# A change to a kernel

A Trainium2 kernel in raw Bass for eight cores. Each change is traced through the code before it is run; then its result is given, and at the end why.

## The inputs

The reference program's inputs, by name, type and shape, before any split over the cores:

~~~text
dense_ctx: float32 [512, 16]
ids: int32 [512, 64]
tbl_0: float32 [12500, 16]
tbl_1: float32 [1000, 16]
tbl_2: float32 [1000, 16]
tbl_3: float32 [125000, 16]
tbl_4: float32 [12500, 16]
tbl_5: float32 [1250, 16]
tbl_6: float32 [12500, 16]
tbl_7: float32 [125000, 16]
tbl_8: float32 [1000, 16]
tbl_9: float32 [1250, 16]
tbl_10: float32 [125000, 16]
tbl_11: float32 [12500, 16]
tbl_12: float32 [1250, 16]
tbl_13: float32 [125000, 16]
tbl_14: float32 [1250, 16]
tbl_15: float32 [1000, 16]
tbl_16: float32 [1250, 16]
tbl_17: float32 [1250, 16]
tbl_18: float32 [12500, 16]
tbl_19: float32 [1000, 16]
tbl_20: float32 [12500, 16]
tbl_21: float32 [12500, 16]
tbl_22: float32 [12500, 16]
tbl_23: float32 [125000, 16]
tbl_24: float32 [1250, 16]
tbl_25: float32 [12500, 16]
tbl_26: float32 [125000, 16]
tbl_27: float32 [1000, 16]
tbl_28: float32 [1250, 16]
tbl_29: float32 [1000, 16]
tbl_30: float32 [125000, 16]
tbl_31: float32 [1250, 16]
tbl_32: float32 [125000, 16]
tbl_33: float32 [12500, 16]
tbl_34: float32 [125000, 16]
tbl_35: float32 [1000, 16]
tbl_36: float32 [1250, 16]
tbl_37: float32 [1000, 16]
tbl_38: float32 [12500, 16]
tbl_39: float32 [12500, 16]
tbl_40: float32 [1250, 16]
tbl_41: float32 [125000, 16]
tbl_42: float32 [125000, 16]
tbl_43: float32 [12500, 16]
tbl_44: float32 [1250, 16]
tbl_45: float32 [1000, 16]
tbl_46: float32 [12500, 16]
tbl_47: float32 [125000, 16]
tbl_48: float32 [12500, 16]
tbl_49: float32 [1000, 16]
tbl_50: float32 [125000, 16]
tbl_51: float32 [12500, 16]
tbl_52: float32 [12500, 16]
tbl_53: float32 [1000, 16]
tbl_54: float32 [12500, 16]
tbl_55: float32 [1250, 16]
tbl_56: float32 [1000, 16]
tbl_57: float32 [1000, 16]
tbl_58: float32 [1000, 16]
tbl_59: float32 [1250, 16]
tbl_60: float32 [12500, 16]
tbl_61: float32 [1250, 16]
tbl_62: float32 [1250, 16]
tbl_63: float32 [1000, 16]
W_top1: float32 [400, 512]
b_top1: float32 [512]
W_top2: float32 [512, 256]
b_top2: float32 [256]
W_top3: float32 [256, 1]
L0_rec_W0: float32 [4096, 128]
L0_rec_W1: float32 [8192, 128]
L0_rec_W2: float32 [8192, 128]
~~~

## The kernel

This version passes the check below. Parts that the changes do not touch are left out, as marked.

~~~python
from contextlib import ExitStack
import numpy as np
import concourse.bass as bass
from concourse import mybir
ALU = mybir.AluOpType
ACT = mybir.ActivationFunctionType
AX = mybir.AxisListType
F32 = mybir.dt.float32
F32R = mybir.dt.float32r
I32 = mybir.dt.int32
CORES = 8
P = 128
B = 512
S = B // CORES
F = 64
D = 16
N = 128
TS = P // D
TILES = S // TS
H1, H2 = 512, 256
BLOCK = 32
FG = F + 1
GROUPS = [[0], [1], [2, 3], [4, 5], [6, 7]]
NG = len(GROUPS)
GROUP_OF = {t: g for g, tiles in enumerate(GROUPS) for t in tiles}
WIDE = max(len(tiles) for tiles in GROUPS) * P
WIDTH = [len(tiles) * P for tiles in GROUPS]
LOOKUPS = [len(tiles) * TS // 2 for tiles in GROUPS]
LOOKUP0 = [sum(LOOKUPS[:g]) for g in range(NG)]
TURN = 4
NT0 = BLOCK // 2 + 1
WARMUP = 7
TURN_LEAD = 2
TURNED = [1, 2, 3, 4, 8, 12, 16]
ZBUFS = 12
POOL_PRODUCTS = [[] for _ in GROUPS]
Z_INDEX = {}
for g in range(NG):
    for n in range(NT0):
        Z_INDEX[g, n] = sum((n in POOL_PRODUCTS[g]) == (m in POOL_PRODUCTS[h]) for h, m in Z_INDEX)
POOL_Z = [sum(len(POOL_PRODUCTS[h]) for h in range(g)) for g in range(NG + 1)]
DVE_Z = [g * NT0 - POOL_Z[g] for g in range(NG + 1)]
QUAD = 4
QUADS = F // QUAD
SLOTS = TILES * QUADS
YBANKS = 5
TMPS = 6
ROLES = [
    "DDFPPDPVPDPVDPDP",
    "FPDPDPDPPDPVDPVD",
    "FDPDPVPDPDPDPDPD",
    "FDPDPVPDPDPDPDPD",
    "FDPDPVPDPDPDPDPD",
    "FDPDPVPDPDPDVDVD",
    "FDPDPVPDPDPDVDVD",
    "FPDPDPVPVDVVDDDD",
]
ROLE = "".join(ROLES)
FIRST_D = [t * QUADS + ROLES[t].index("D") for t in range(TILES)]
ADD_LAG = 3
CHUNKS = 8
CH = F // CHUNKS
AHEAD = 3
WHOLE_QUADS = 11
EARLY = -1
HIGH_AT = [-1, 0, 1, 3, 4, 6, 8, 9]
LOW_AT = [1, 3, 16, 18, 20, 7, 9, 11]
HIGH_ORDER = sorted(range(CHUNKS), key=lambda c: HIGH_AT[c])
LOW_ORDER = sorted(range(CHUNKS), key=lambda c: LOW_AT[c])
HIGH0_AFTER = 0
BASE_AT = [None, 2, 11]
W0_SUM_AT, W0_SUM_SLOT = 10, 6
def spread(g, head, tail):
    first, last = GROUPS[g - 1][0] * QUADS + head, (GROUPS[g - 1][-1] + 1) * QUADS - tail
    return [first + j * (last - first) // (STEPS - 1) for j in range(STEPS)]
L0_LAG = 5
STEPS = NT0 + L0_LAG
HEAD = [None, 4, -3, 5, 0]
TAIL = [None, 5, 5, 5, 5]
STEP_SLOT = [None] + [spread(g, HEAD[g], TAIL[g]) for g in range(1, NG)]
POOL_LEAD = 2
POOL_PRODUCTS_AT = {}
# ... lines 83 to 85 left out
HALVES = 5
HALVES_SLOT = [None] + [GROUPS[g][0] * QUADS - HALVES for g in range(1, NG)]
XT_AT = [None, 3, -2, 5, 0]
XT_SLOT = [None] + [GROUPS[g - 1][0] * QUADS + XT_AT[g] for g in range(1, NG)]
FOLD_FROM = [5] * (TILES - 1) + [3]
H1_SLOT = [10] * (TILES - 1) + [8]
G_SLOT = [15] * (TILES - 1) + [12]
BD_SLOT = [12] * (TILES - 2) + [2, 2]
SH = S // 2
LIN1_BANK = [None, 3, 4, 0]
G_LAST_BANK = [1, 2]
NARROW = SLOTS - 2
L2_AT = 123
L2_SECOND = F // 2
COLS = P // SH
LATE_LOOKUPS = [(2, k) for k in range(LOOKUPS[2])]
LOOKUP_FROM = {3: 6, 4: 32}
LOOKUP_STEP = 2
LOOKUP_SLOT = {}
# ... lines 105 to 107 left out
EARLY_LOOKUPS = [(g, k) for g in range(2) for k in range(LOOKUPS[g])]
def acc_ops():
    ops = [(k, 0, k) for k in range(SLOTS) if ROLE[k] == "D"]
    ops += [(v_slot(k), 1, k) for k in range(SLOTS) if ROLE[k] == "V"]
    return [k for _, _, k in sorted(ops)]
def v_slot(k):
    t = k // QUADS
    return min(k + (ADD_LAG if t < TILES - 1 else 1), (t + 1) * QUADS - 1)
ACC_INDEX = {k: e for e, k in enumerate(acc_ops())}
ACT_QUADS = [k for k in range(SLOTS) if ROLE[k] != "D"]
ACT_INDEX = {k: e for e, k in enumerate(ACT_QUADS)}
SECOND = [t * QUADS + ROLES[t].index("P") for t in range(TILES)]
POOL_QUADS = [k for k in range(SLOTS) if ROLE[k] == "P" and k not in SECOND]
CHAIN = {k: sum(m // QUADS == k // QUADS and m < k for m in POOL_QUADS) % 2 ^ (k // QUADS == TILES - 1) for k in POOL_QUADS}
CHAIN_INDEX = {k: sum(m < k and CHAIN[m] == CHAIN[k] for m in POOL_QUADS) for k in POOL_QUADS}
TMP_QUADS = [k for k in range(SLOTS) if ROLE[k] in "PV" and k not in SECOND]
TMP_INDEX = {k: e for e, k in enumerate(TMP_QUADS)}
CHUNKS_AT = {}
# ... lines 126 to 128 left out
TOP_SLOT, TOP_STEP = 101, 3
def accs_through(slot):
    return sum((v_slot(k) if ROLE[k] == "V" else k) <= slot for k in ACC_INDEX)
def accs_by(t):
    return sum(k < t * QUADS for k in ACC_INDEX)
def adds_by(t, chain):
    return sum(k < t * QUADS and CHAIN[k] == chain for k in POOL_QUADS)
def acts_by(t):
    return sum(k < t * QUADS for k in ACT_QUADS)
def tower(nc, tables, ids, mask, mask2, eye, eye2, eye4, w0a, w0b, w1, w2, dense, wt1, wt1d, bt1, wt2, bt2, wt3, y):
    with ExitStack() as ctx:
        def sb(name, shape, dt=F32):
            return ctx.enter_context(nc.sbuf_tensor(name, shape, dt))
        def psum(name, shape):
            return ctx.enter_context(nc.psum_tensor(name, shape, F32))
        def sem(name):
            return ctx.enter_context(nc.semaphore(name))
# ... lines 146 to 157 left out
        w0 = sb("w0", [P, NT0, N])
# ... lines 159 to 165 left out
        select = sb("select", [P, 2, P])
        xs = sb("xs", [P, TILES, F])
# ... lines 168 to 171 left out
        acc_d = sb("acc_d", [P, 2, QUAD * N])
        acc_p = sb("acc_p", [P, 2, 2, QUAD * N])
# ... lines 174 to 184 left out
        yq = psum("yq", [P, YBANKS, QUAD * N])
# ... lines 186 to 191 left out
        warmup_ready = sem("warmup_ready")
        ones_ready = sem("ones_ready")
        looked_up = [sem(f"looked_up{g}") for g in range(NG)]
        ident_in = sem("ident_in")
        masks_in = sem("masks_in")
        w0_in = [sem("w0_in0"), sem("w0_in1"), sem("w0_in2")]
        w0_sum = [sem("w0_sum0"), sem("w0_sum1"), sem("w0_sum2"), sem("w0_sum3")]
        w1_in = [sem(f"w1_in{c}") for c in range(CHUNKS)]
        w1_hi_ready = sem("w1_hi_ready")
        w1_lo_ready = sem("w1_lo_ready")
        w2_in = sem("w2_in")
        top_in = sem("top_in")
        select_ready = sem("select_ready")
        selected = sem("selected")
# ... lines 206 to 226 left out
        acc_half = sem("acc_half")
        pool_add = [sem("pool_add0"), sem("pool_add1")]
        fold = sem("fold")
# ... lines 230 to 246 left out
        w0b_sb = gbuf[:].rearrange("p i s -> p (i s)")[:, 0:(NT0 - 2) * N].rearrange("p (t n) -> p t n", n=N)
# ... lines 248 to 250 left out
        wt2_sb, wt3_sb, hid1, hid2, h2part = (
            z_flat[:, a:b].rearrange("p (k f) -> p k f", f=f) for a, b, f in
            ((0, 1024, H2), (1024, 1152, P), (1152, 1408, S), (1408, 1536, P), (1536, 1792, N)))
        wt3_sb, hid2 = wt3_sb[:, 0, :], hid2[:, 0, :]
        bt2_sb = z_flat[0:1, 1792:1792 + H2]
        W0_PARTS = [(1, 6), (6, 11), (11, NT0 - 1)]
        W0_SUMS = [(0, 1, 6), (1, 6, 11), (2, 13, NT0 - 1), (2, 11, 13)]
        l0acc, xt, xt0 = l0bank[:, 0:WIDE], l0bank[:, WIDE:], yq[:, YBANKS - 1, 0:F]
        xa_out, xb_out = gx[:, 0:WIDE], small[:, 512 - WIDE:]
        xa_first, xb_first = [gx[:, 0:F], small[:, 0:F]], [yq[:, 1, 0:F], yq[:, 2, 0:F]]
        select_a, select_b = select[:, 0, :], select[:, 1, :]
        g_halves = [gx[:, 0:TS // 2 * FG], small[:, 512 - TS // 2 * FG:]]
        l2_out = [l0bank[:, 0:N], l0bank[:, N:2 * N]]
# ... lines 264 to 274 left out
        TOP_LOADED = 16 * (len(large_loads) + len(small_loads))
        block = ctx.enter_context(nc.Block())
        def raw_cols(g, rows):
            k = LOOKUP0[g]
            return raw[rows, k:k + LOOKUPS[g], :].rearrange("p k d -> p (k d)")
        def base_pieces(g):
            half, buf = WIDTH[g] // 2, g % 2
            pieces = []
            for h in range(2):
                cols, r0 = slice(h * half, (h + 1) * half), h * F
                pieces += [(xa[0:F, buf, cols], raw_cols(g, slice(r0, r0 + F))),
                           (xb[0:F, buf, cols], raw_cols(g, slice(r0, r0 + F))),
                           (xa[F:P, buf, cols], raw_cols(g, slice(r0, r0 + F))),
                           (xb[F:F + BLOCK, buf, cols], raw_cols(g, slice(r0 + BLOCK, r0 + F))),
                           (xb[F + BLOCK:P, buf, cols], raw_cols(g, slice(r0, r0 + BLOCK)))]
            return pieces
        def wait_product(engine, g, n):
            if n in POOL_PRODUCTS[g]:
                engine.wait_ge(z_pool, Z_INDEX[g, n] + 1)
            else:
                engine.wait_ge(z_ready, Z_INDEX[g, n] + 1)
        def make_product(engine, nc_engine, g, n, done):
            a, b = (0, TURN) if n == NT0 - 1 else (n // TURN, n % TURN)
            cols, zi = slice(0, WIDTH[g]), g * NT0 + n
            if n > 0 or g > 0:
                engine.wait_ge(turned, g * len(TURNED) + sum(m <= n for m in TURNED))
            if zi >= ZBUFS:
                engine.wait_ge(z_used, zi - ZBUFS + 1)
            in_a = xa_turned[:, a - 1, cols] if a else xa[:, g % 2, cols]
            in_b = xb_turned[:, b - 1, cols] if b else xb[:, g % 2, cols]
            nc_engine.tensor_tensor(z[:, zi % ZBUFS, cols], in_a, in_b, ALU.mult).then_inc(done, 1)
        def wait_base(engine, g):
            if g == 0:
                engine.wait_ge(base_act, 2)
                engine.wait_ge(base_dve, 2)
            elif g == 1:
                engine.wait_ge(base1_act, 2)
            elif g == 2:
                engine.wait_ge(base2_act, 2)
            else:
                engine.wait_ge(base_in[g], 16 * 10)
        def every_other_pair(ap, odd):
            return ap.rearrange("p (a b m) n -> p a b (m n)", b=2, m=2)[:, :, odd, :]
        def quads(sl):
            return sl.rearrange("p (m n) -> p m n", n=N)
        @block.sync
        def _(sp):
            sp.dma_start(ids_sb[:], ids).then_inc(ids_in, 16)
            for part, (a, b) in enumerate(W0_PARTS):
                if part == 2:
                    sp.wait_ge(lookups_issued, 1)
                first, last = (0 if part == 0 else a), (NT0 if b == NT0 - 1 else b)
                sp.dma_start(w0[:, first:last, :], w0a[:, first:last, :]).then_inc(w0_in[part], 16)
                sp.dma_start(w0b_sb[:, a - 1:b - 1, :], w0b[:, a - 1:b - 1, :]).then_inc(w0_in[part], 16)
                if part == 0:
                    sp.dma_start(ident[:], eye).then_inc(ident_in, 16)
            for c in range(CHUNKS):
                if c >= AHEAD:
                    sp.wait_ge(w1_in[c - AHEAD], 16)
                sp.dma_start(stage[c], w1[:, c * CH:(c + 1) * CH, :]).then_inc(w1_in[c], 16)
                if c == 0:
                    sp.dma_start(half_mask[0:F, :], mask[0:F, 0:TS // 2]).then_inc(masks_in, 16)
                    sp.dma_start(half_mask[F:P, :], mask2[F:P, :]).then_inc(masks_in, 16)
            def bring_base(g):
                sp.wait_ge(looked_up[g], 16 * LOOKUPS[g])
                sp.wait_ge(z_ready, DVE_Z[g - 1])
                if POOL_Z[g - 1] > 0:
                    sp.wait_ge(z_pool, POOL_Z[g - 1])
                sp.wait_ge(xt_ready, g - 1)
                for out, in_ in base_pieces(g):
                    sp.dma_start(out, in_).then_inc(base_in[g], 16)
            sp.wait_ge(y_ready, WHOLE_QUADS)
            sp.wait_ge(w1_hi_ready, CHUNKS)
            sp.wait_ge(w1_lo_ready, len(LOW_ORDER))
            bring_base(3)
            for e in range(2 * CHUNKS):
                if e == W2_LATE:
                    bring_base(4)
                c = e // 2 * CH
                sp.wait_ge(y_ready, W2_SLOT + e * W2_STEP)
                sp.dma_start(every_other_pair(w2_sb[:, c:c + CH, :], e % 2), every_other_pair(w2[:, c:c + CH, :], e % 2)).then_inc(w2_in, 16)
            sp.wait_ge(z_used, NG * NT0)
            for out, in_ in small_loads:
                sp.dma_start(out, in_).then_inc(top_in, 16)
            for e, (out, in_) in enumerate(large_loads):
                sp.wait_ge(y_ready, TOP_SLOT + e * TOP_STEP)
                sp.dma_start(out, in_).then_inc(top_in, 16)
            sp.wait_ge(y_in_sbuf, 1)
            sp.dma_start(y, y_sb[:]).then_inc(y_out, 16)
            sp.wait_ge(y_out, 16)
        @block.gpsimd
        def _(pool):
            def lookup(g, k):
                col = LOOKUP0[g] + k
                nc.gpsimd.indirect_dma_start(out=raw[:, col, :], out_offset=None, in_=tables,
                                             in_offset=bass.IndirectOffsetOnAxis(ap=idx[:, col:col + 1], axis=0)
                                             ).then_inc(looked_up[g], 16)
            def block_diagonal(t):
                g = GROUP_OF[t]
                pool.wait_ge(xs_ready, g + 1)
                pool.wait_ge(xs_hi_ready, g + 1)
                if t == GROUPS[g][0]:
                    tiles = slice(t, t + len(GROUPS[g]))
                    nc.gpsimd.tensor_tensor(xs_lo[:, tiles, :], xs[:, tiles, :], xs_hi[:, tiles, :].bitcast(F32),
                                            ALU.subtract).then_inc(xs_lo_ready, 1)
                if t >= 2:
                    pool.wait_ge(g_ready, 2 * (t - 1))
                pool.wait_ge(xs_lo_ready, g + 1)
                for out, in_ in ((bd_hi, xs_hi), (bd_lo, xs_lo)):
                    nc.gpsimd.tensor_tensor(out[:, t % 2, :, 0:F], in_[:, t:t + 1, :].bitcast(F32).to_broadcast([P, TS // 2, F]),
                                            half_mask[:].unsqueeze(2).to_broadcast([P, TS // 2, F]), ALU.mult).then_inc(bd_ready, 1)
            def add(k):
                t = k // QUADS
                chain = CHAIN[k]
                pool.wait_ge(act_quad, ACT_INDEX[k] + 1)
                if CHAIN_INDEX[k] > 0:
                    pool.wait_ge(pool_add[chain], 16 * CHAIN_INDEX[k])
                nc.gpsimd.dma_start(acc_p[:, t % 2, chain, :], tmp[:, TMP_INDEX[k] % TMPS, :], accum_op=ALU.add
                                    ).then_inc(pool_add[chain], 16)
            pool.wait_ge(ids_in, 16)
            nc.gpsimd.tensor_tensor(idx[:], ids_sb[:, 0:S // 2], ids_sb[:, S // 2:].to_broadcast([P, S // 2]), ALU.add).then_inc(idx_ready, 1)
            pool.wait_ge(idx_ready, 1)
            for n, (g, k) in enumerate(EARLY_LOOKUPS):
                if n == LOOKUPS[0]:
                    nc.gpsimd.memset(y_sb[:], 0.0).then_inc(lookups_issued, 1)
                lookup(g, k)
            pool.wait_ge(z_used, NT0)
            for g, k in LATE_LOOKUPS:
                lookup(g, k)
            pool.wait_ge(masks_in, 16 * 2)
            for out, op in ((bd_hi, ALU.mult), (bd_lo, ALU.subtract)):
                both = half_mask[:].unsqueeze(1).to_broadcast([P, 2, TS // 2])
                nc.gpsimd.tensor_tensor(out[:, :, :, F], both, both, op).then_inc(bd_ready, 1)
            for s in range(SLOTS):
                if s % QUADS == BD_SLOT[s // QUADS]:
                    block_diagonal(s // QUADS)
                for g, n in POOL_PRODUCTS_AT.get(s, ()):
                    if n == POOL_PRODUCTS[g][0]:
                        wait_base(pool, g)
                    make_product(pool, nc.gpsimd, g, n, z_pool)
                for g, k in LOOKUP_SLOT.get(s, ()):
                    lookup(g, k)
                if s in CHAIN:
                    add(s)
            for g in range(NG):
                pool.wait_ge(looked_up[g], 16 * LOOKUPS[g])
        @block.scalar
        def _(act):
            def copy(out, in_, done):
                nc.scalar.activation(out, in_, ACT.Copy).then_inc(done, 1)
            def w1_high(c):
                act.wait_ge(w1_in[c], 16)
                copy(w1_hi[:, c * CH * N:(c + 1) * CH * N], stage[c].rearrange("p i n -> p (i n)"), w1_hi_ready)
            def high(g):
                act.wait_ge(z_used, (g + 1) * NT0)
                if g >= 2:
                    act.wait_ge(y_ready, (GROUPS[g - 2][-1] + 1) * QUADS)
                copy(h0_hi[:, g % 2, 0:WIDTH[g]], l0acc[:, 0:WIDTH[g]], h0_hi_ready)
            def x_out(g):
                act.wait_ge(xt_ready, g + 1)
                n = len(GROUPS[g])
                tiles, x = slice(GROUPS[g][0], GROUPS[g][0] + n), (xt[:, 0:n * F] if g > 0 else xt0).rearrange("p (t i) -> p t i", i=F)
                copy(xs[:, tiles, :], x, xs_ready)
                act.wait_ge(xs_ready, g + 1)
                copy(xs_hi[:, tiles, :], xs[:, tiles, :], xs_hi_ready)
            def scale(k):
                t, q = k // QUADS, k % QUADS
                if ROLE[k] == "F" or k == SECOND[t]:
                    act.wait_ge(xs_ready, GROUP_OF[t] + 1)
                    if t >= 2:
                        act.wait_ge(fold, 4 * (t - 2) + 2)
                    out = acc_p[:, t % 2, 0 if ROLE[k] == "F" else 1, :]
                else:
                    m = TMP_INDEX[k]
                    if m >= TMPS:
                        before = TMP_QUADS[m - TMPS]
                        if ROLE[before] == "P":
                            act.wait_ge(pool_add[CHAIN[before]], 16 * (CHAIN_INDEX[before] + 1))
                        else:
                            act.wait_ge(acc_half, 2 * ACC_INDEX[before] + 2)
                    out = tmp[:, m % TMPS, :]
                act.wait_ge(y_ready, k + 1)
                for m in range(QUAD):
                    i = q * QUAD + m
                    ins = nc.scalar.activation(out[:, m * N:(m + 1) * N], yq[:, k % YBANKS, m * N:(m + 1) * N], ACT.Copy,
                                               scale=xs[:, t, i:i + 1])
                ins.then_inc(act_quad, 1)
            def g_out(t):
                act.wait_ge(g_ready, 2 * (t + 1))
                for half in range(2):
                    s0 = t * TS + half * TS // 2
                    copy(gbuf[:, :, s0:s0 + TS // 2].rearrange("p i s -> p s i"), g_halves[half].rearrange("p (s i) -> p s i", i=FG),
                         g_taken)
            def g_out_last(first, last):
                s0 = (TILES - 1) * TS
                copy(gbuf[:, first:last, s0:s0 + TS // 2].rearrange("p i s -> p s i"),
                     g_last[0].rearrange("p (s i) -> p s i", i=FG)[:, :, first:last], g_taken)
            def h1_high(t):
                act.wait_ge(fold, 4 * t + 4)
                if t >= 2:
                    act.wait_ge(g_ready, 2 * (t - 1))
                copy(h1_hi[:, t % 2, :], h1[:, t % 2, :], h1_hi_ready)
            def rows_out(g, done):
                cols = slice(0, WIDTH[g])
                act.wait_ge(selected, 4 * g + 3)
                copy(xa[:, g % 2, cols], xa_out[:, cols], done)
                act.wait_ge(selected, 4 * g + 4)
                copy(xb[:, g % 2, cols], xb_out[:, cols], done)
            act.wait_ge(ident_in, 16)
# ... lines 484 to 490 left out
            for h in range(2):
                act.wait_ge(selected, 1 + h)
                copy(xa[:, 0, h * F:(h + 1) * F], xa_first[h], base_act)
            x_out(0)
            for e, c in enumerate(HIGH_ORDER):
                if e == HIGH0_AFTER:
                    act.wait_ge(z_used, NT0)
                    copy(h0_whole[:], l0acc[:, 0:P], h0_whole_ready)
                    high(0)
# ... lines 500 to 526 left out
            copy(h2part[:, 0, :], l2_out[0], h2part_ready)
            act.wait_ge(g_ready, 2 * TILES)
            g_out_last(0, L2_SECOND)
            g_out_last(L2_SECOND, FG)
            act.wait_ge(l2_ready, 2)
            copy(h2part[:, 1, :], l2_out[1], h2part_ready)
            act.wait_ge(top_in, TOP_LOADED)
            for m in range(0, H1 // P, 2):
                act.wait_ge(lin1, m + 1)
                nc.scalar.activation(hid1[:, m, :], lin1_out[m], ACT.Relu, bias=bt1_sb[:, m:m + 1]).then_inc(hid1_act, 1)
        @block.vector
        def _(dve):
            def w0_add(e):
                part, a, b = W0_SUMS[e]
                dve.wait_ge(w0_in[part], 32)
                nc.vector.tensor_tensor(w0[:, a:b, :], w0[:, a:b, :], w0b_sb[:, a - 1:b - 1, :], ALU.add).then_inc(w0_sum[e], 1)
            def w1_low(c):
                cols = slice(c * CH * N, (c + 1) * CH * N)
                dve.wait_ge(w1_hi_ready, HIGH_ORDER.index(c) + 1)
                nc.vector.tensor_tensor(w1_lo[:, cols], stage[c].rearrange("p i n -> p (i n)"), w1_hi[:, cols].bitcast(F32),
                                        ALU.subtract).then_inc(w1_lo_ready, 1)
            def turn(g, n):
                cols = slice(0, WIDTH[g])
                if n < TURN:
                    out, in_, by = xb_turned[:, n - 1, cols], xb[:, g % 2, cols], n
                elif n == NT0 - 1:
                    out, in_, by = xb_turned[:, TURN - 1, cols], xb[:, g % 2, cols], n
                else:
                    out, in_, by = xa_turned[:, n // TURN - 1, cols], xa[:, g % 2, cols], -n
                nc.vector.stream_shuffle(out, in_, [(u + by) % BLOCK for u in range(BLOCK)]).then_inc(turned, 1)
            def product(g, n):
                if n == 0:
                    wait_base(dve, g)
                    if g >= 1 and POOL_Z[g] > 0:
                        dve.wait_ge(z_pool, POOL_Z[g])
                    for first in range(1, TURN_LEAD):
                        turn(g, first)
                if n not in POOL_PRODUCTS[g]:
                    make_product(dve, nc.vector, g, n, z_ready)
                if n + TURN_LEAD in TURNED:
                    turn(g, n + TURN_LEAD)
            def low(g):
                cols = slice(0, WIDTH[g])
                dve.wait_ge(h0_hi_ready, g + 1)
                nc.vector.tensor_tensor(h0_lo[:, g % 2, cols], l0acc[:, cols], h0_hi[:, g % 2, cols].bitcast(F32),
                                        ALU.subtract).then_inc(h0_lo_ready, 1)
                first = GROUPS[g][0] * TS
                nc.vector.tensor_reduce(h0sum[:, first:first + WIDTH[g] // D], l0acc[:, cols].rearrange("p (s d) -> p s d", d=D),
                                        AX.X, ALU.add).then_inc(h0_summed, 1)
            def h1_low(t):
                dve.wait_ge(h1_hi_ready, t + 1)
                nc.vector.tensor_tensor(h1_lo[:, t % 2, :], h1[:, t % 2, :], h1_hi[:, t % 2, :].bitcast(F32),
                                        ALU.subtract).then_inc(h1_lo_ready, 1)
            def accumulate(k):
                t, q = k // QUADS, k % QUADS
                e, acc = ACC_INDEX[k], acc_d[:, t % 2, :]
                dve.wait_ge(y_ready, k + 1)
                if k >= NARROW:
                    for m in range(QUAD):
                        i, cols = q * QUAD + m, slice(m % 2 * N, (m % 2 + 1) * N)
                        if m == 0:
                            dve.wait_ge(fold, 4 * t + 3)
                        if m % 2 == 0:
                            dve.wait_ge(acc_half, 2 * e + m // 2)
                        ins = nc.vector.scalar_tensor_tensor(out=acc[:, cols], in0=yq[:, k % YBANKS, m * N:(m + 1) * N],
                                                             scalar=xs[:, t, i:i + 1], in1=acc[:, cols], op0=ALU.mult, op1=ALU.add)
                        if m % 2 == 1:
                            ins.then_inc(acc_half, 1)
                    return
                if NARROW - 2 <= k < NARROW:
                    dve.wait_ge(fold, 4 * t + 3 - (NARROW - k))
                if k == FIRST_D[t]:
                    dve.wait_ge(xs_ready, GROUP_OF[t] + 1)
                    if t >= 2:
                        dve.wait_ge(fold, 4 * (t - 1))
                    nc.vector.tensor_tensor(quads(acc), quads(yq[:, k % YBANKS, :]),
                                            xs[:, t, q * QUAD:(q + 1) * QUAD].unsqueeze(2).to_broadcast([P, QUAD, N]),
                                            ALU.mult).then_inc(acc_half, 2)
                    return
                for m in range(QUAD):
                    i, cols = q * QUAD + m, slice(m * N, (m + 1) * N)
                    if m % 2 == 0:
                        dve.wait_ge(acc_half, 2 * e - 1 + m // 2)
                    ins = nc.vector.scalar_tensor_tensor(out=acc[:, cols], in0=yq[:, k % YBANKS, cols], scalar=xs[:, t, i:i + 1],
                                                         in1=acc[:, cols], op0=ALU.mult, op1=ALU.add)
                    if m % 2 == 1:
                        ins.then_inc(acc_half, 1)
            def add(k):
                e, acc = ACC_INDEX[k], acc_d[:, (k // QUADS) % 2, :]
                dve.wait_ge(act_quad, ACT_INDEX[k] + 1)
                dve.wait_ge(acc_half, 2 * e)
                nc.vector.tensor_tensor(acc, acc, tmp[:, TMP_INDEX[k] % TMPS, :], ALU.add).then_inc(acc_half, 2)
            def fold_step(t, step):
                acc = acc_d[:, t % 2, :]
                if step < 2:
                    if step == 0:
                        dve.wait_ge(acc_half, 2 * accs_by(t + 1))
                        dve.wait_ge(act_quad, acts_by(t + 1))
                    else:
                        dve.wait_ge(fold, 4 * t + 1)
                    dve.wait_ge(pool_add[step], 16 * adds_by(t + 1, step))
                    nc.vector.tensor_tensor(acc, acc, acc_p[:, t % 2, step, :], ALU.add).then_inc(fold, 1)
                elif step == 2:
                    dve.wait_ge(fold, 4 * t + 2)
                    nc.vector.tensor_tensor(acc[:, 0:2 * N], acc[:, 0:2 * N], acc[:, 2 * N:4 * N], ALU.add).then_inc(fold, 1)
                else:
                    dve.wait_ge(fold, 4 * t + 3)
                    if t >= 2:
                        dve.wait_ge(g_ready, 2 * (t - 1))
                    nc.vector.tensor_tensor(h1[:, t % 2, :], acc[:, 0:N], acc[:, N:2 * N], ALU.add).then_inc(fold, 1)
            def fold_last(step):
                t = TILES - 1
                acc = acc_d[:, t % 2, :]
                if step < 2:
                    chain = step
                    dve.wait_ge(acc_half, 2 * accs_through(NARROW - 3 + step))
                    dve.wait_ge(act_quad, ACT_INDEX[SECOND[t]] + 1)
                    dve.wait_ge(pool_add[chain], 16 * adds_by(TILES, chain))
                    if step == 1:
                        dve.wait_ge(fold, 4 * t + 1)
                    nc.vector.tensor_tensor(acc, acc, acc_p[:, t % 2, chain, :], ALU.add).then_inc(fold, 1)
                elif step == 2:
                    dve.wait_ge(fold, 4 * t + 2)
                    dve.wait_ge(acc_half, 2 * accs_through(NARROW - 1))
                    nc.vector.tensor_tensor(acc[:, 0:2 * N], acc[:, 0:2 * N], acc[:, 2 * N:4 * N], ALU.add).then_inc(fold, 1)
                else:
                    dve.wait_ge(acc_half, 2 * accs_by(TILES))
                    dve.wait_ge(g_ready, 2 * (t - 1))
                    nc.vector.tensor_tensor(h1_hi[:, t % 2, :], acc[:, 0:N], acc[:, N:2 * N], ALU.add).then_inc(h1_hi_ready, 1)
                    nc.vector.tensor_tensor(h1[:, t % 2, :], acc[:, 0:N], acc[:, N:2 * N], ALU.add).then_inc(fold, 1)
            nc.vector.memset(acc_d[:, 0, :], 0.0).then_inc(warmup_ready, 1)
            nc.vector.memset(ones[:], 1.0).then_inc(ones_ready, 1)
            w0_add(0)
            w0_add(1)
            for h in range(2):
                dve.wait_ge(selected, 3 + h)
                nc.vector.tensor_copy(xb[:, 0, h * F:(h + 1) * F], xb_first[h]).then_inc(base_dve, 1)
            for n in range(NT0):
                if n == W0_SUM_AT:
                    w0_add(2)
                product(0, n)
            for c in LOW_ORDER:
                if LOW_AT[c] == EARLY:
                    w1_low(c)
            low(0)
            for s in range(SLOTS):
                t, q = s // QUADS, s % QUADS
                for c in LOW_ORDER:
                    if LOW_AT[c] == s:
                        w1_low(c)
                if s == W0_SUM_SLOT:
                    dve.wait_ge(z_used, NT0)
                    w0_add(3)
                if ROLE[s] == "D":
                    accumulate(s)
                for k in range(t * QUADS, s + 1):
                    if ROLE[k] == "V" and v_slot(k) == s:
                        add(k)
                if t >= 1 and 0 <= q - FOLD_FROM[t] < 4:
                    fold_step(t - 1, q - FOLD_FROM[t])
                if NARROW - 3 <= s < NARROW:
                    fold_last(s - NARROW + 3)
                if t >= 1 and q == H1_SLOT[t] + 1:
                    h1_low(t - 1)
                for g in range(1, NG):
                    for j in range(STEPS):
                        if s == STEP_SLOT[g][j] and j < NT0:
                            product(g, j)
                    if s == HALVES_SLOT[g]:
                        low(g)
            fold_last(3)
            dve.wait_ge(fold, 4 * TILES)
            h1_low(TILES - 1)
            dve.wait_ge(g_ready, 2 * TILES)
            s0 = S - TS // 2
            for first, last in ((0, L2_SECOND), (L2_SECOND, FG)):
                nc.vector.tensor_copy(gbuf[:, first:last, s0:S].rearrange("p i s -> p s i"),
                                      g_last[1].rearrange("p (s i) -> p s i", i=FG)[:, :, first:last]).then_inc(g_taken_last, 1)
            dve.wait_ge(h2turned, 1)
            nc.vector.tensor_copy(h2sum[:], h2_out).then_inc(h2sum_ready, 1)
            dve.wait_ge(top_in, TOP_LOADED)
            for m in range(1, H1 // P, 2):
                dve.wait_ge(lin1, m + 1)
                nc.vector.tensor_scalar(hid1[:, m, :], lin1_out[m], bt1_sb[:, m:m + 1], 0.0, ALU.add, ALU.max).then_inc(hid1_dve, 1)
            dve.wait_ge(lin2, 1)
            nc.vector.scalar_tensor_tensor(out=hid2, in0=lin2_out, scalar=0.0, in1=wt3_sb, op0=ALU.max, op1=ALU.mult,
                                           accum_out=y_half[:]).then_inc(y_half_ready, 1)
            dve.wait_ge(lin3, 1)
            nc.vector.tensor_copy(y_sb[:], y_out_bank).then_inc(y_in_sbuf, 1)
        @block.tensor
        def _(pe):
            def select_rows(g):
                pe.wait_ge(looked_up[g], 16 * LOOKUPS[g])
                if g == 0:
                    for outs, select in ((xa_first, select_a), (xb_first, select_b)):
                        for h in range(2):
                            rows = slice(h * F, (h + 1) * F)
                            nc.tensor.matmul(outs[h], select[rows, :], raw_cols(g, rows), start=True, stop=True).then_inc(selected, 1)
                    return
                half = WIDTH[g] // 2
                for h in range(2):
                    rows, cols = slice(h * F, (h + 1) * F), slice(h * half, (h + 1) * half)
                    if h == 1:
                        pe.wait_ge(selected, 4 * g + 2)
                    for out, select in ((xa_out, select_a), (xb_out, select_b)):
                        nc.tensor.matmul(out[:, cols], select[rows, :], raw_cols(g, rows), start=True, stop=True).then_inc(selected, 1)
            def turn_x(g):
                if g == 0:
                    pe.wait_ge(base_act, 2)
                    nc.tensor.transpose(xt0, xa[0:F, 0, 0:P], ident[0:F, 0:F]).then_inc(xt_ready, 1)
                    return
                if g == 1:
                    pe.wait_ge(base1_act, 2)
                elif g == 2:
                    pe.wait_ge(base2_act, 2)
                else:
                    pe.wait_ge(base_in[g], 16 * 10)
                pe.wait_ge(h0_lo_ready, g)
                pe.wait_ge(h0_summed, g)
                for j in range(len(GROUPS[g])):
                    ins = nc.tensor.transpose(xt[:, j * F:(j + 1) * F], xa[0:F, g % 2, j * P:(j + 1) * P], ident[0:F, 0:F])
                ins.then_inc(xt_ready, 1)
            def contract(g, n):
                zi, out = g * NT0 + n, l0acc[:, 0:WIDTH[g]]
                if n == 0 and g > 0:
                    pe.wait_ge(xs_ready, g + 1)
                first, last = n == 0, n == NT0 - 1
                wait_product(pe, g, n)
                moving = z[:, zi % ZBUFS, 0:WIDTH[g]]
                if g == 0 and n in range(*W0_SUMS[3][1:]):
                    nc.tensor.matmul(out, w0[:, n, :], moving, start=first, stop=False)
                    nc.tensor.matmul(out, w0b_sb[:, n - 1, :], moving, start=False, stop=last).then_inc(z_used, 1)
                    return
                if g == 1 and n == W0_SUMS[3][1]:
                    pe.wait_ge(w0_sum[3], 1)
                nc.tensor.matmul(out, w0[:, n, :], moving, start=first, stop=last).then_inc(z_used, 1)
            def bank_free(k):
                if ROLE[k] == "D":
                    pe.wait_ge(acc_half, 2 * ACC_INDEX[k] + 2)
                else:
                    pe.wait_ge(act_quad, ACT_INDEX[k] + 1)
            def l2_free():
                pe.wait_ge(h0_summed, NG)
                pe.wait_ge(xs_ready, NG)
                pe.wait_ge(w2_in, 32 * CHUNKS)
                pe.wait_ge(g_taken, TILES)
            def quad(k):
                t, q = k // QUADS, k % QUADS
                g = GROUP_OF[t]
                if k < WHOLE_QUADS:
                    pe.wait_ge(h0_whole_ready, 1)
                    pe.wait_ge(w1_in[q * QUAD // CH], 16)
                if k == WHOLE_QUADS or q == 0 and g > 0 and t == GROUPS[g][0]:
                    pe.wait_ge(h0_lo_ready, g + 1)
                for c in CHUNKS_AT.get(k, ()):
                    pe.wait_ge(w1_lo_ready, LOW_ORDER.index(c) + 1)
                if k == YBANKS - 1:
                    pe.wait_ge(xs_ready, 1)
# ... lines 785 to 789 left out
                if k < WHOLE_QUADS:
                    c, i = q * QUAD // CH, q * QUAD % CH
                    nc.tensor.matmul(bank, h0_whole[:], stage[c][:, i:i + QUAD, :].rearrange("p i n -> p (i n)"),
                                     start=True, stop=True).then_inc(y_ready, 1)
                    return
                nc.tensor.matmul(bank, h0_hi[:, g % 2, lhs], w1_hi[:, rhs], start=True, stop=False)
                nc.tensor.matmul(bank, h0_hi[:, g % 2, lhs], w1_lo[:, rhs], start=False, stop=False)
                nc.tensor.matmul(bank, h0_lo[:, g % 2, lhs], w1_hi[:, rhs], start=False, stop=True).then_inc(y_ready, 1)
            def layer2(half, i):
                rows = slice(i % COLS * SH, (i % COLS + 1) * SH)
                ins = nc.tensor.matmul(l2_out[half][rows, :], gbuf[:, i, half * SH:(half + 1) * SH], w2_sb[:, i, :],
                                       start=(i < COLS), stop=(i >= F - COLS))
                if i == F - 1:
                    ins.then_inc(l2_ready, 1)
            def h2_turn(half):
                pe.wait_ge(h2part_ready, half + 1)
                ins = nc.tensor.matmul(h2_out[:, half * SH:(half + 1) * SH], h2part[:, half, :], ident4[:], start=True, stop=True)
                if half == 1:
                    ins.then_inc(h2turned, 1)
            def lin1_h1(m):
                nc.tensor.matmul(lin1_out[m], wt1_sb[:, 1, m * P:(m + 1) * P], h1sum, start=False, stop=False)
            def g_product(t):
                pe.wait_ge(h1_hi_ready, t + 1)
                pe.wait_ge(bd_ready, 2 * (t + 2))
                out = g_halves
                if t == TILES - 1:
                    out = g_last
                elif t >= 1:
                    pe.wait_ge(g_taken, 2 * t)
                terms = ((h1_hi, bd_hi), (h1_hi, bd_lo), (h1_lo, bd_hi))
                for e, (left, right) in enumerate(terms):
                    if left is h1_lo:
                        pe.wait_ge(h1_lo_ready, t + 1)
                    for half in range(2):
                        rows = slice(half * P // 2, (half + 1) * P // 2)
                        last = e == len(terms) - 1
                        ins = nc.tensor.matmul(out[half], left[rows, t % 2, :], right[rows, t % 2].rearrange("p s i -> p (s i)"),
                                               start=(e == 0), stop=last)
                        if last:
                            ins.then_inc(g_ready, 1)
            def lin1_h0(m):
                if m == 0:
                    pe.wait_ge(g_taken, 2 * TILES - 2)
                else:
                    bank_free(SLOTS - 1 - (SLOTS - 1 - LIN1_BANK[m]) % YBANKS)
                nc.tensor.matmul(lin1_out[m], wt1_sb[:, 0, m * P:(m + 1) * P], h0sum[:], start=True, stop=False)
            pe.wait_ge(warmup_ready, 1)
            for _ in range(WARMUP):
                nc.tensor.matmul(yq[:, 0, :], acc_d[:, 0, 0:P], acc_d[:, 0, :], start=True, stop=True)
            pe.wait_ge(ident_in, 16)
            pe.wait_ge(select_ready, 10)
            select_rows(0)
            turn_x(0)
            for n in range(NT0):
                for e, (part, a, b) in enumerate(W0_SUMS):
                    if n == (0 if e == 0 else a):
                        if e < 3:
                            pe.wait_ge(w0_sum[e], 1)
                        else:
                            pe.wait_ge(w0_in[part], 32)
                contract(0, n)
            for s in range(SLOTS):
                t, q = s // QUADS, s % QUADS
                quad(s)
                if t >= 1 and q == G_SLOT[t]:
                    g_product(t - 1)
                for g in range(1, NG):
                    if g < len(BASE_AT) and s == BASE_AT[g]:
                        select_rows(g)
                    if s == XT_SLOT[g]:
                        turn_x(g)
                    for j in range(L0_LAG, STEPS):
                        if s == STEP_SLOT[g][j]:
                            contract(g, j - L0_LAG)
                if s == L2_AT:
# ... lines 865 to 873 left out
            pe.wait_ge(ones_ready, 1)
            pe.wait_ge(g_taken, 2 * TILES - 2)
            for half in range(H2 // P):
                nc.tensor.matmul(lin2_out[half * S:(half + 1) * S, :], ones[:], bt2_sb[:, half * P:(half + 1) * P],
# ... lines 878 to 884 left out
            for i in range(F):
                if i % L2_SECOND == 0:
                    pe.wait_ge(g_taken, 2 * TILES - 1 + i // L2_SECOND)
                    pe.wait_ge(g_taken_last, 1 + i // L2_SECOND)
                layer2(1, i)
# ... lines 890 to 895 left out
            for m in all_m:
                nc.tensor.matmul(lin1_out[m], wt1_sb[:, 2, m * P:(m + 1) * P], h2sum[:], start=False, stop=True).then_inc(lin1, 1)
            for n in all_m:
                if n % 2 == 0:
# ... lines 900 to 902 left out
                for half in range(H2 // P):
                    ins = nc.tensor.matmul(lin2_out[half * S:(half + 1) * S, :], hid1[:, n, :], wt2_sb[:, n, half * P:(half + 1) * P],
                                           start=False, stop=(n == H1 // P - 1))
            ins.then_inc(lin2, 1)
            pe.wait_ge(y_half_ready, 1)
            nc.tensor.matmul(y_out_bank, y_half[:], ident2[:], start=True, stop=True).then_inc(lin3, 1)
def kernel(**inputs):
    import concourse.bacc as _bacc
# ... lines 911 to 915 left out
    part, tile = np.arange(P)[:, None], np.arange(NT0)[None, :]
# ... lines 917 to 921 left out
    w0 = a["L0_rec_W0"]
    def by_rows(w, rows):
        return np.ascontiguousarray(w.reshape(-1, rows, w.shape[-1]).transpose(1, 0, 2))
    mask = (np.arange(P)[:, None] // D == np.arange(TS)).astype(np.float32)
# ... lines 926 to 938 left out
    for core in range(CORES):
        rows = slice(core * S, (core + 1) * S)
# ... lines 941 to 948 left out
    args = [nc.dram_tensor(n, x.shape, mybir.dt.from_np(x.dtype), kind="ExternalInput").ap() for n, x in maps[0].items()]
    args.append(nc.dram_tensor("y_dram", (1, S), F32, kind="ExternalOutput").ap())
# ... lines 951 to 954 left out
~~~

## The check

Each version is built for the chip and then run in the instruction-level simulator with its race detector on. The run must end, and the outputs must be finite and agree with the reference within bounds. A version can fail by a data race, a semaphore race, a deadlock, NaN or inf, wrong values, a read of memory that it has not written, or a refusal by the build. The simulator fills memory that was never written with NaN and refuses most reads of bytes that still belong to an earlier tile. The race detector takes semaphore waits and drains, with what follows from them, as order. Queue order serves between TensorE's matmuls and transposes, except in the row-tile case below; on another engine it does not order a compute instruction's write after an earlier compute instruction's read, whatever the distance. It also counts as data races, when nothing orders them, two engines on one PSUM bank and 32-partition quadrant, reads included; two matmuls from different row tiles of one tiling mode into one bank and quadrant; and two Pool instructions in which different Q7 cores both read or both write the same 16 partitions, the cores being counted from each operand's start partition. A wait on an engine's compute instruction covers its earlier compute instructions. Most reads of SBUF or PSUM bytes last written under another tensor's name are refused, padding included.

## Change 1, to the kernel above

~~~diff
--- before.py
+++ after.py
@@ -29,7 +29,8 @@
 LOOKUP0 = [sum(LOOKUPS[:g]) for g in range(NG)]
 TURN = 4
 NT0 = BLOCK // 2 + 1
-WARMUP = 7
+WARMUP = 8
+FILL = 2
 TURN_LEAD = 2
 TURNED = [1, 2, 3, 4, 8, 12, 16]
 ZBUFS = 12
@@ -53,7 +54,7 @@
     "FDPDPVPDPDPDPDPD",
     "FDPDPVPDPDPDVDVD",
     "FDPDPVPDPDPDVDVD",
-    "FPDPDPVPVDVVDDDD",
+    "FPDPDPVPVDVVDVVD",
 ]
 ROLE = "".join(ROLES)
 FIRST_D = [t * QUADS + ROLES[t].index("D") for t in range(TILES)]
@@ -69,7 +70,7 @@
 LOW_ORDER = sorted(range(CHUNKS), key=lambda c: LOW_AT[c])
 HIGH0_AFTER = 0
 BASE_AT = [None, 2, 11]
-W0_SUM_AT, W0_SUM_SLOT = 10, 6
+W0_SUM_SLOT = 6
 def spread(g, head, tail):
     first, last = GROUPS[g - 1][0] * QUADS + head, (GROUPS[g - 1][-1] + 1) * QUADS - tail
     return [first + j * (last - first) // (STEPS - 1) for j in range(STEPS)]
@@ -94,7 +95,7 @@
 SH = S // 2
 LIN1_BANK = [None, 3, 4, 0]
 G_LAST_BANK = [1, 2]
-NARROW = SLOTS - 2
+FOLD_LAST = [SLOTS - 4, SLOTS - 2]
 L2_AT = 123
 L2_SECOND = F // 2
 COLS = P // SH
@@ -195,7 +196,7 @@
         ident_in = sem("ident_in")
         masks_in = sem("masks_in")
         w0_in = [sem("w0_in0"), sem("w0_in1"), sem("w0_in2")]
-        w0_sum = [sem("w0_sum0"), sem("w0_sum1"), sem("w0_sum2"), sem("w0_sum3")]
+        w0_sum = [sem("w0_sum0"), sem("w0_sum1"), sem("w0_sum2")]
         w1_in = [sem(f"w1_in{c}") for c in range(CHUNKS)]
         w1_hi_ready = sem("w1_hi_ready")
         w1_lo_ready = sem("w1_lo_ready")
@@ -254,7 +255,6 @@
         wt3_sb, hid2 = wt3_sb[:, 0, :], hid2[:, 0, :]
         bt2_sb = z_flat[0:1, 1792:1792 + H2]
         W0_PARTS = [(1, 6), (6, 11), (11, NT0 - 1)]
-        W0_SUMS = [(0, 1, 6), (1, 6, 11), (2, 13, NT0 - 1), (2, 11, 13)]
         l0acc, xt, xt0 = l0bank[:, 0:WIDE], l0bank[:, WIDE:], yq[:, YBANKS - 1, 0:F]
         xa_out, xb_out = gx[:, 0:WIDE], small[:, 512 - WIDE:]
         xa_first, xb_first = [gx[:, 0:F], small[:, 0:F]], [yq[:, 1, 0:F], yq[:, 2, 0:F]]
@@ -536,10 +536,10 @@
                 nc.scalar.activation(hid1[:, m, :], lin1_out[m], ACT.Relu, bias=bt1_sb[:, m:m + 1]).then_inc(hid1_act, 1)
         @block.vector
         def _(dve):
-            def w0_add(e):
-                part, a, b = W0_SUMS[e]
+            def w0_add(part):
+                a, b = W0_PARTS[part]
                 dve.wait_ge(w0_in[part], 32)
-                nc.vector.tensor_tensor(w0[:, a:b, :], w0[:, a:b, :], w0b_sb[:, a - 1:b - 1, :], ALU.add).then_inc(w0_sum[e], 1)
+                nc.vector.tensor_tensor(w0[:, a:b, :], w0[:, a:b, :], w0b_sb[:, a - 1:b - 1, :], ALU.add).then_inc(w0_sum[part], 1)
             def w1_low(c):
                 cols = slice(c * CH * N, (c + 1) * CH * N)
                 dve.wait_ge(w1_hi_ready, HIGH_ORDER.index(c) + 1)
@@ -581,20 +581,9 @@
                 t, q = k // QUADS, k % QUADS
                 e, acc = ACC_INDEX[k], acc_d[:, t % 2, :]
                 dve.wait_ge(y_ready, k + 1)
-                if k >= NARROW:
-                    for m in range(QUAD):
-                        i, cols = q * QUAD + m, slice(m % 2 * N, (m % 2 + 1) * N)
-                        if m == 0:
-                            dve.wait_ge(fold, 4 * t + 3)
-                        if m % 2 == 0:
-                            dve.wait_ge(acc_half, 2 * e + m // 2)
-                        ins = nc.vector.scalar_tensor_tensor(out=acc[:, cols], in0=yq[:, k % YBANKS, m * N:(m + 1) * N],
-                                                             scalar=xs[:, t, i:i + 1], in1=acc[:, cols], op0=ALU.mult, op1=ALU.add)
-                        if m % 2 == 1:
-                            ins.then_inc(acc_half, 1)
-                    return
-                if NARROW - 2 <= k < NARROW:
-                    dve.wait_ge(fold, 4 * t + 3 - (NARROW - k))
+                for e_fold, slot in enumerate(FOLD_LAST):
+                    if k > slot:
+                        dve.wait_ge(fold, 4 * t + 1 + e_fold)
                 if k == FIRST_D[t]:
                     dve.wait_ge(xs_ready, GROUP_OF[t] + 1)
                     if t >= 2:
@@ -638,19 +627,18 @@
                 t = TILES - 1
                 acc = acc_d[:, t % 2, :]
                 if step < 2:
-                    chain = step
-                    dve.wait_ge(acc_half, 2 * accs_through(NARROW - 3 + step))
+                    dve.wait_ge(acc_half, 2 * accs_through(FOLD_LAST[step]))
                     dve.wait_ge(act_quad, ACT_INDEX[SECOND[t]] + 1)
-                    dve.wait_ge(pool_add[chain], 16 * adds_by(TILES, chain))
+                    dve.wait_ge(pool_add[step], 16 * adds_by(TILES, step))
                     if step == 1:
                         dve.wait_ge(fold, 4 * t + 1)
-                    nc.vector.tensor_tensor(acc, acc, acc_p[:, t % 2, chain, :], ALU.add).then_inc(fold, 1)
+                    nc.vector.tensor_tensor(acc, acc, acc_p[:, t % 2, step, :], ALU.add).then_inc(fold, 1)
                 elif step == 2:
                     dve.wait_ge(fold, 4 * t + 2)
-                    dve.wait_ge(acc_half, 2 * accs_through(NARROW - 1))
+                    dve.wait_ge(acc_half, 2 * accs_by(TILES))
                     nc.vector.tensor_tensor(acc[:, 0:2 * N], acc[:, 0:2 * N], acc[:, 2 * N:4 * N], ALU.add).then_inc(fold, 1)
                 else:
-                    dve.wait_ge(acc_half, 2 * accs_by(TILES))
+                    dve.wait_ge(fold, 4 * t + 3)
                     dve.wait_ge(g_ready, 2 * (t - 1))
                     nc.vector.tensor_tensor(h1_hi[:, t % 2, :], acc[:, 0:N], acc[:, N:2 * N], ALU.add).then_inc(h1_hi_ready, 1)
                     nc.vector.tensor_tensor(h1[:, t % 2, :], acc[:, 0:N], acc[:, N:2 * N], ALU.add).then_inc(fold, 1)
@@ -662,8 +650,6 @@
                 dve.wait_ge(selected, 3 + h)
                 nc.vector.tensor_copy(xb[:, 0, h * F:(h + 1) * F], xb_first[h]).then_inc(base_dve, 1)
             for n in range(NT0):
-                if n == W0_SUM_AT:
-                    w0_add(2)
                 product(0, n)
             for c in LOW_ORDER:
                 if LOW_AT[c] == EARLY:
@@ -676,7 +662,7 @@
                         w1_low(c)
                 if s == W0_SUM_SLOT:
                     dve.wait_ge(z_used, NT0)
-                    w0_add(3)
+                    w0_add(2)
                 if ROLE[s] == "D":
                     accumulate(s)
                 for k in range(t * QUADS, s + 1):
@@ -684,8 +670,8 @@
                         add(k)
                 if t >= 1 and 0 <= q - FOLD_FROM[t] < 4:
                     fold_step(t - 1, q - FOLD_FROM[t])
-                if NARROW - 3 <= s < NARROW:
-                    fold_last(s - NARROW + 3)
+                if s in FOLD_LAST:
+                    fold_last(FOLD_LAST.index(s))
                 if t >= 1 and q == H1_SLOT[t] + 1:
                     h1_low(t - 1)
                 for g in range(1, NG):
@@ -694,6 +680,7 @@
                             product(g, j)
                     if s == HALVES_SLOT[g]:
                         low(g)
+            fold_last(2)
             fold_last(3)
             dve.wait_ge(fold, 4 * TILES)
             h1_low(TILES - 1)
@@ -715,21 +702,21 @@
             nc.vector.tensor_copy(y_sb[:], y_out_bank).then_inc(y_in_sbuf, 1)
         @block.tensor
         def _(pe):
-            def select_rows(g):
-                pe.wait_ge(looked_up[g], 16 * LOOKUPS[g])
-                if g == 0:
-                    for outs, select in ((xa_first, select_a), (xb_first, select_b)):
-                        for h in range(2):
-                            rows = slice(h * F, (h + 1) * F)
-                            nc.tensor.matmul(outs[h], select[rows, :], raw_cols(g, rows), start=True, stop=True).then_inc(selected, 1)
-                    return
+            def select_first():
+                pe.wait_ge(looked_up[0], 16 * LOOKUPS[0])
+                for outs, select in ((xa_first, select_a), (xb_first, select_b)):
+                    for h in range(2):
+                        rows = slice(h * F, (h + 1) * F)
+                        nc.tensor.matmul(outs[h], select[rows, :], raw_cols(0, rows), start=True, stop=True).then_inc(selected, 1)
+            def select_rows(g, h):
                 half = WIDTH[g] // 2
-                for h in range(2):
-                    rows, cols = slice(h * F, (h + 1) * F), slice(h * half, (h + 1) * half)
-                    if h == 1:
-                        pe.wait_ge(selected, 4 * g + 2)
-                    for out, select in ((xa_out, select_a), (xb_out, select_b)):
-                        nc.tensor.matmul(out[:, cols], select[rows, :], raw_cols(g, rows), start=True, stop=True).then_inc(selected, 1)
+                rows, cols = slice(h * F, (h + 1) * F), slice(h * half, (h + 1) * half)
+                if h == 0:
+                    pe.wait_ge(looked_up[g], 16 * LOOKUPS[g])
+                else:
+                    pe.wait_ge(selected, 4 * g + 2)
+                for out, select in ((xa_out, select_a), (xb_out, select_b)):
+                    nc.tensor.matmul(out[:, cols], select[rows, :], raw_cols(g, rows), start=True, stop=True).then_inc(selected, 1)
             def turn_x(g):
                 if g == 0:
                     pe.wait_ge(base_act, 2)
@@ -753,12 +740,12 @@
                 first, last = n == 0, n == NT0 - 1
                 wait_product(pe, g, n)
                 moving = z[:, zi % ZBUFS, 0:WIDTH[g]]
-                if g == 0 and n in range(*W0_SUMS[3][1:]):
+                if g == 0 and n in range(*W0_PARTS[2]):
                     nc.tensor.matmul(out, w0[:, n, :], moving, start=first, stop=False)
                     nc.tensor.matmul(out, w0b_sb[:, n - 1, :], moving, start=False, stop=last).then_inc(z_used, 1)
                     return
-                if g == 1 and n == W0_SUMS[3][1]:
-                    pe.wait_ge(w0_sum[3], 1)
+                if g == 1 and n == W0_PARTS[2][0]:
+                    pe.wait_ge(w0_sum[2], 1)
                 nc.tensor.matmul(out, w0[:, n, :], moving, start=first, stop=last).then_inc(z_used, 1)
             def bank_free(k):
                 if ROLE[k] == "D":
@@ -838,15 +825,17 @@
                 nc.tensor.matmul(yq[:, 0, :], acc_d[:, 0, 0:P], acc_d[:, 0, :], start=True, stop=True)
             pe.wait_ge(ident_in, 16)
             pe.wait_ge(select_ready, 10)
-            select_rows(0)
+            select_first()
             turn_x(0)
+            for _ in range(FILL):
+                nc.tensor.matmul(yq[:, 0, 0:P], acc_d[:, 0, 0:P], acc_d[:, 0, 0:P], start=True, stop=True)
             for n in range(NT0):
-                for e, (part, a, b) in enumerate(W0_SUMS):
-                    if n == (0 if e == 0 else a):
-                        if e < 3:
-                            pe.wait_ge(w0_sum[e], 1)
+                for part, (a, b) in enumerate(W0_PARTS):
+                    if n == (0 if part == 0 else a):
+                        if part < 2:
+                            pe.wait_ge(w0_sum[part], 1)
                         else:
-                            pe.wait_ge(w0_in[part], 32)
+                            pe.wait_ge(w0_in[2], 32)
                 contract(0, n)
             for s in range(SLOTS):
                 t, q = s // QUADS, s % QUADS
@@ -854,8 +843,8 @@
                 if t >= 1 and q == G_SLOT[t]:
                     g_product(t - 1)
                 for g in range(1, NG):
-                    if g < len(BASE_AT) and s == BASE_AT[g]:
-                        select_rows(g)
+                    if g < len(BASE_AT) and 0 <= BASE_AT[g] - s < 2:
+                        select_rows(g, 1 - (BASE_AT[g] - s))
                     if s == XT_SLOT[g]:
                         turn_x(g)
                     for j in range(L0_LAG, STEPS):
~~~

### Trace

**1. The hunks in order.**
- `WARMUP` goes 7 to 8 and `FILL = 2` is new: PSUM bank `yq[:, 0]`, reads of `acc_d[:, 0]`.
- The last row of `ROLES` becomes `FPDPDPVPVDVVDVVD`: quads 125 and 126 turn from D to V. Touches `acc_half`, `act_quad`, `tmp`.
- `W0_SUM_AT` goes, `W0_SUMS` becomes `W0_PARTS`, and `w0_sum` has three semaphores: `w0`, `w0b_sb`.
- `NARROW` becomes `FOLD_LAST = [124, 126]`: `acc_d[:, 1]`, `fold`.
- `accumulate` loses its narrow form and gains fold waits; `fold_last` gets new counts; step 2 moves after the loop.
- `select_rows` splits into `select_first` and `select_rows(g, h)`, one half per slot: banks `gx` and `small`.
- `contract` uses `W0_PARTS[2]` in group 0.

**2. Warm-up and fill.** Could the two fill matmuls meet another engine in their bank? They write `yq[:, 0, 0:P]`. At this time DVE reads `xb_first` in banks 1 and 2, and `xt0` is in bank 4. Bank 0 is next written by quad 0, also on TensorE. The operand `acc_d[:, 0, 0:P]` was written by the memset, which `warmup_ready` covers. Its next writer is `accumulate(0)`, behind `dve.wait_ge(y_ready, k + 1)`; quad 0 is issued after the fills on PE, and a wait on it covers them. This closes.

**3. Sums of w0.** Part 2 is planes 11 to 15. In group 0, n = 11, 13 and 15 each run two matmuls, w0 and w0b, with one `z_used` increment. The first of these follows `pe.wait_ge(w0_in[2], 32)`. n = 16 lies outside `range(11, 16)` and carries `stop=last`. DVE then adds planes 11 to 15 at slot 6, after `dve.wait_ge(z_used, NT0)`, so all group 0 reads of those planes are over. Group 1 reaches n = 11 behind `pe.wait_ge(w0_sum[2], 1)`, and later n follow on the PE queue. Does `gbuf`, which holds `w0b_sb`, get overwritten earlier? The first `g_out(0)` needs `g_ready` 2, hence `h1_hi_ready` 1, hence `fold` 4, which DVE produces at slot 21 or later. The add is complete by then, as an earlier DVE instruction. This closes; no reference to `w0_sum[3]` remains in the printed lines.

**4. Split selection.** For g = 1, `0 <= 2 - s < 2` gives h = 0 at s = 1 and h = 1 at s = 2; for g = 2, s = 10 and 11. Do two row tiles collide in `gx`? Rows 64 to 127 wait `selected >= 4 * g + 2`: 6 for g = 1, that is 4 from the first group and 2 from half 0. That orders the row tiles. The old contents of `gx` and `small` for g = 0 were read by ACT, and `turn_x(0)` waited `base_act` 2 before. For g = 2 the readers are group 1's `rows_out`, and `turn_x(1)` at slot 3 waits `base1_act` 2, before slot 10. The second half's start flag clears bits, not the first half's data, as the Trainium skill's PSUM page states. This closes.

**5. Order of tile 7.** The tile begins at slot 112. D quads are 114, 116, 121, 124 and 127. V quads are 118, 120, 122, 123, 125, 126, and `v_slot` adds 1: slots 119, 121, 123, 124, 126, 127. `acc_ops` sorts this as 114, 116, 118, 121, 120, 122, 124, 123, 125, 127, 126. DVE issues in the same order, D before V in a slot. With x = `ACC_INDEX[114]`, the indices are x for 114, x+6 for 124, x+7 for 123, x+8 for 125, x+9 for 127, x+10 for 126. The counters agree with the queue.

**6. DVE from slot 124 on.**
- s = 124: `accumulate(124)`, then `add(123)`, which brings `acc_half` to 2(x+8). Then `fold_last(0)` waits `2 * accs_through(124)` = 2(x+8), reads and writes the whole `acc`, and raises `fold` to 29.
- s = 125: V, with `v_slot` 126, so nothing on `acc`. `h1_low(6)` was at q = 9, slot 121; group 4's products are placed within tiles 4 and 5.
- s = 126: `add(125)`, then `fold_last(1)`.
- s = 127: `accumulate(127)` and `add(126)`.

What orders `add(125)` after `fold_last(0)`? Its lines are `dve.wait_ge(act_quad, ACT_INDEX[k] + 1)` and `dve.wait_ge(acc_half, 2 * e)`. Here 2e = 2(x+8), already met by `add(123)`, which precedes the fold. `fold_last(0)` increments `fold`, not `acc_half`. The new `dve.wait_ge(fold, 4 * t + 1 + e_fold)` stands in `accumulate` only, and no accumulate lies between.

**7. Could `act_quad` bring the order indirectly?** `act_quad` for 125 comes from `scale(125)`. Its `tmp` slot was last used by TMP quad 117, a P, so it waits on a Pool DMA add. It also waits `y_ready` 126. Quad 125 reuses the bank of quad 120, whose release by `bank_free` is `act_quad`, not DVE. `g_product(6)` at slot 124 waits on h1 of tile 6, produced by slot 121. The printed `fold` waits on ACT are `h1_high(t)` and the early `acc_p` reuse; for tile 6 the former needs 28, and 29 is named only on DVE inside `accumulate` and `fold_last(1)`. Parts of `quad` and the ACT main loop are left out, but no printed line links `fold` 29 to `add(125)`.

**8. Do the two accesses conflict?** `fold_last(0)` reads and writes `acc_d[:, 1, :]`, all 512 columns, and `add(125)` reads and writes the same columns. The check says DVE queue order does not order a write after an earlier read. The Trainium skill's Vector page also says the per-op drain does not make a same-engine read-after-write safe without a semaphore. So the pair is unordered on every schedule. The old code had no V add after its first final fold: the last V fell in slot 124 and the fold in slot 125.

**9. The other new neighbours.** `fold_last(1)` waits `accs_through(126)`, which covers `add(125)`, and `fold` 29. `accumulate(127)` waits `fold` 29 and 30. `add(126)` waits `acc_half` 2(x+10), which includes both increments of `accumulate(127)`, issued after fold 1. `fold_last(2)` waits `fold` 30 and all of `acc_half`; step 3 waits `fold` 31. These close, and none creates a cycle: every `fold` and `acc_half` count awaited here is raised earlier on DVE.

**10. Chain bases.** Pool quads 115 and 119 are on chain 1, 117 on chain 0. `fold_last(0)` waits on chain 0's DMA and on `SECOND` of ACT, which covers the F copy. Unaffected.

**11. Forecast.** The finding is step 6: the missing `fold` wait in front of `add(125)`. It is structural and needs no special timing; values would probably be near right, so the race detector is what meets it. No deadlock or illegal operand was found. A data race is expected.

Verdict before the run: it fails with a data race (chance of passing: 5 in 100).

### Result

The version failed with a data race.

~~~text
RaceCondition: Single-core race (core 0)
READ(acc_d) without proper synchronization with prior op WRITE(acc_d) which is DVE instruction #378, but this READ is only synchronized with DVE instructions through #377.
Prior Instruction I-1849 : DVE TensorTensor wait:S[pool_add0]>=320 out=[dt.float32@acc_d_set+512:[[1024, 128], [1, 512]]] in=[dt.float32@acc_d_set+512:[[1024, 128], [1, 512]], dt.float32@acc_p_set+1024:[[2048, 128], [1, 512]]] op=AluOpType.add  update:S[fold]++1
Current Instruction I-1852 : DVE TensorTensor out=[dt.float32@acc_d_set+512:[[1024, 128], [1, 512]]] in=[dt.float32@acc_d_set+512:[[1024, 128], [1, 512]], dt.float32@tmp_set+2048:[[3072, 128], [1, 512]]] op=AluOpType.add  update:S[acc_half]+=2
~~~

## Trying a fix

Step 6 found this. DVE #378, I-1849, is `fold_last(0)` on the 512 columns at `acc_d+512`, raising only `fold`. I-1852 is `add(125)`, ordered only through #377, `add(123)`. `add(126)` has no `fold` wait of its own either; both need one inside `add`.

~~~diff
--- before.py
+++ after.py
@@ -603,4 +603,7 @@
             def add(k):
                 e, acc = ACC_INDEX[k], acc_d[:, (k // QUADS) % 2, :]
+                for e_fold, slot in enumerate(FOLD_LAST):
+                    if v_slot(k) > slot:
+                        dve.wait_ge(fold, 4 * (TILES - 1) + 1 + e_fold)
                 dve.wait_ge(act_quad, ACT_INDEX[k] + 1)
                 dve.wait_ge(acc_half, 2 * e)
~~~

`add(125)` runs in slot 126, so it waits `fold` 29, raised in slot 124. `add(126)` runs in slot 127 and waits 29 and 30, the latter raised in slot 126 after `add(125)`. `add(123)` runs in slot 124 and gains no wait. Both counts come from earlier DVE instructions, so no cycle arises. The remaining risk is a second fault behind this one, in the tail or in left-out lines; the printed waits there recount cleanly. Chance of passing: 90 in 100.

The patched version passed the check.

The run confirms that the order is repaired; the patched version was not run on a chip. The patch cures the fault through the wait for `fold` 29 in front of `add(125)` and keeps the change whole. "both need one inside `add`" is false for `add(126)`: its `acc_half` wait already covers `accumulate(127)`, which waits for 29 and 30. Its two new waits are redundant.

## Why change 1 failed

The check's rule decides: queue order on DVE does not stand in for a wait, and a wait for a count that an instruction before the fold already reached does not place a later instruction behind the fold. Before the change, `accumulate(124)` waited for `fold` 29 and `add(123)` then waited for its `acc_half`. The Trainium skill's Vector page measured stale reads of a tail and of a scalar; whether this full-width read would go stale on a chip is unclear.

The trace in hindsight. The forecast was right, and step 6 decided it, with step 7 finding no indirect order through `act_quad`. Step 8 is false at "The old code had no V add after its first final fold". With `NARROW` = 126 the first three final folds ran at slots 123, 124 and 125, so only the third fell "in slot 125", and `add(123)` at slot 124 followed the first. Step 7 left open parts of `quad` and the ACT loop; the message settles that they give no order. Step 11's remark on near-right values was a guess, not run. Step 3 names only n = 11, 13 and 15, but `range(11, 16)` gives 12 and 14 two matmuls as well.

To carry over. When a role row or fold slot moves, list every read and write of the accumulator issued after each fold and find its own or inherited wait on that fold's semaphore or on a later compute instruction of the fold's engine, or a drain that gives the order; a wait for a count that an instruction before the fold already reached does not order its waiter after the fold.
